# A change to a kernel

A Trainium2 kernel in raw Bass. Each change is traced through the code before it is run; then its result is given, and at the end why.

## The inputs

The reference program's inputs, by name, type and shape:

~~~text
L0_attn_x: float32 [32, 512, 256]
L0_attn_Wq: float32 [256, 256]
L0_attn_bq: float32 [256]
L0_attn_Wk: float32 [256, 256]
L0_attn_bk: float32 [256]
L0_attn_Wv: float32 [256, 256]
L0_attn_bv: float32 [256]
L0_attn_Wp: float32 [256, 256]
L0_attn_bp: float32 [256]
L0_attn_Wo: float32 [256, 256]
L0_attn_bo: float32 [256]
L0_attn_u: float32 [1, 16, 1, 16]
L0_attn_v: float32 [1, 16, 1, 16]
L0_ffn_gate_w: float32 [256, 8]
L0_ffn_w1: float32 [8, 256, 1024]
L0_ffn_w2: float32 [8, 1024, 256]
~~~

## The kernel

This version passes the check below. Parts that the changes do not touch are left out, as marked.

~~~python
from contextlib import ExitStack
import numpy as np
import concourse.bass as bass
from concourse import mybir
ALU = mybir.AluOpType
ACT = mybir.ActivationFunctionType
F32 = mybir.dt.float32
F32R = mybir.dt.float32r
BF16 = mybir.dt.bfloat16
U32 = mybir.dt.uint32
AX_X = mybir.AxisListType.X
P = 128
D = 256
DC = D // P
B = 32
S = 512
TT = S // P
H = 16
HD = D // H
NQ = 4
QH = H // NQ
COPIES = P // (QH * HD)
ROWS = COPIES * HD
NE = 8
F = 1024
FC = F // P
CAP = 2 * S // NE
HALF = B // 2
GB = 4
NG = B // GB
EPS = 1e-5
NEG = -3.0e38
SPLITS = ((0, 0), (0, 1), (1, 0))
def wait(eng, sem, value):
    if isinstance(value, int) and value <= 0:
        return
    eng.wait_ge(sem, value)
def wait_alone(eng, sem, value):
    wait(eng, sem, value)
    if not isinstance(value, int):
        eng.nop(nofuse=True)
def first_apart(eng, n, body):
    body(0)
    with eng.Fori(1, n) as i:
        body(i)
def ends_apart(eng, n, body):
    body(0)
    with eng.Fori(1, n - 1) as i:
        body(i)
    body(n - 1)
class Memory:
    def __init__(self, nc, ctx, phase):
        self.nc, self.ctx, self.phase = nc, ctx, phase
    def sb(self, name, shape, dt=F32):
        return self.ctx.enter_context(self.nc.sbuf_tensor(f"{self.phase}_{name}", shape, dt))
    def ps(self, name, shape):
        return self.ctx.enter_context(self.nc.psum_tensor(f"{self.phase}_{name}", shape, F32))
    def sem(self, name):
        return self.ctx.enter_context(self.nc.semaphore(f"{self.phase}_{name}"))
def shape_constants():
# ... lines 61 to 66 left out
    first_row = np.tile(np.repeat(np.arange(B, dtype=np.float32) * S, NE), (P, 1))
# ... lines 68 to 110 left out
                def body(i):
                    for s in range(2):
                        b = i * 2 + s
                        wait_alone(sp, normed, b + 1)
                        sp.dma_start(xn_d[bass.ds(b, 1)].rearrange("o (t p) d -> p (o t) d", p=P), xn[:, s]).then_inc(stored[s], 16)
                        wait_alone(sp, low, b + 1)
                        sp.dma_start(xt_d[bass.ds(b, 1)].rearrange("o p k c t -> p (o k) c t"), xts[:, s].bitcast(F32)).then_inc(stored[s], 16)
# ... lines 118 to 121 left out
            def _(pool):
                def body(i):
                    for s in range(2):
                        b = i * 2 + s
                        wait_alone(pool, normed, b - 1)
                        pool.dma_start(xin[:, s], x[bass.ds(b, 1)].rearrange("o (t p) d -> p (o t) d", p=P)).then_inc(x_in[s], 16)
                first_apart(pool, B // 2, body)
# ... lines 129 to 135 left out
                def low_part(b, s):
                    dve.wait_ge(high, b + 1)
                    dve.tensor_tensor(xts[:, s, 1], tp[:, s], xts[:, s, 0].bitcast(F32), ALU.subtract).then_inc(low, 1)
# ... lines 139 to 163 left out
                def keep_scores(b, s):
                    act.wait_ge(scored, b + 1)
                    act.activation(gate[:, bass.ds(b, 1)], gp[:, s:s + 1, 0:TT * NE].rearrange("p o (t e) -> p o t e", e=NE),
                                   ACT.Copy).then_inc(kept, 1)
                def body(i):
                    for s in range(2):
                        b = i * 2 + s
                        act.wait_ge(aggr, (b + 1) * TT)
                        act.activation(sd[:, s], mv[:, s, :, 1], ACT.Sqrt, bias=eps[:, :]).then_inc(root, 1)
                        act.wait_ge(turned, b + 1)
                        wait(act, stored[s], i * 32)
                        act.activation(xts[:, s, 0], tp[:, s], ACT.Copy).then_inc(high, 1)
                        if not (isinstance(i, int) and i == 0):
                            keep_scores(b - 2, s)
# ... lines 178 to 184 left out
                def scores(b, s):
                    pe.wait_ge(low, b + 1)
                    wait(pe, kept, b - 1)
                    for t in range(TT):
                        for k, (w, a) in enumerate(SPLITS):
                            for c in range(DC):
                                ins = pe.matmul(gp[:, s, t * NE:(t + 1) * NE], xts[:, s, a, c, t * P:(t + 1) * P],
                                                gws[:, w, c, :], start=(k == 0 and c == 0), stop=(k == 2 and c == DC - 1))
                    ins.then_inc(scored, 1)
                def body(i):
                    for s in range(2):
                        b = i * 2 + s
                        pe.wait_ge(normed, b + 1)
                        wait(pe, low, b - 1)
                        for c in range(DC):
                            for t in range(TT):
                                ins = pe.transpose(tp[:, s, c, t * P:(t + 1) * P], xn[:, s, t, c * P:(c + 1) * P], ident[:, :])
                        ins.then_inc(turned, 1)
                        if not (isinstance(i, int) and b == 0):
                            scores(b - 1, 1 - s)
                first_apart(pe, B // 2, body)
                scores(B - 1, 1)
def route_phase(nc, ident_d, first_row_d, gate, picks_d, probs_d, ffn_d):
    with ExitStack() as ctx:
# ... lines 209 to 240 left out
        with nc.Block() as block:
            @block.sync
            def _(sp):
                sp.dma_start(ident[:, :], ident_d).then_inc(const_in, 16)
                sp.dma_start(first_row[:, :], first_row_d).then_inc(const_in, 16)
                wait_alone(sp, cleared, 1)
                by_part = ffn_d.rearrange("(p c r) d -> p c (r d)", p=P, r=16)
                for c in range(B * S // P // 16):
                    sp.dma_start(by_part[:, c], zero[:, :]).then_inc(zeroed, 16)
                wait_alone(sp, picked, 2)
                sp.dma_start(picks_d, picks[:, :]).then_inc(stored, 16)
                sp.dma_start(probs_d, chosen[:, :]).then_inc(stored, 16)
                wait_alone(sp, stored, 32)
                wait_alone(sp, zeroed, 16 * (B * S // P // 16))
            @block.gpsimd
            def _(pool):
                pool.memset(zero[:, :], 0.0).then_inc(cleared, 1)
            @block.vector
            def _(dve):
# ... lines 260 to 275 left out
                for k in range(CAP // 8):
                    eight = slice(8 * k, 8 * k + 8)
                    src = rows if k == 0 else work
                    for h in range(2):
                        if k:
# ... lines 281 to 293 left out
                for k, (dst, other) in enumerate(((picks, first_row), (chosen, None))):
                    src = tb[:, k].rearrange("p h r -> p (h r)")
                    if other is not None:
                        dve.tensor_tensor(dst[:, :], src, other[:, :], ALU.add).then_inc(picked, 1)
                    else:
                        dve.tensor_copy(dst[:, :], src).then_inc(picked, 1)
            @block.scalar
            def _(act):
                act.wait_ge(step, 2)
                act.activation(p3, p3, ACT.Exp).then_inc(exped, 1)
# ... lines 304 to 317 left out
def attention_phase(nc, w, consts, xt_d, xs_d, att_d, sums_d):
    sin_d, ident_d, spread_d, is_low_d = consts
    LEAD = 5
    LAG = 2
    NX = 8
    NW = 4
    BH = 2 * H
    QUADS = 2 * NQ
    Q_AHEAD = 2
    K_AHEAD = 1
    ITERS = B // 2
    with ExitStack() as ctx:
# ... lines 330 to 396 left out
        def queries_at(kk, last):
            return kk // QH + Q_AHEAD if kk % QH == 0 and not (last and kk // QH + Q_AHEAD >= QUADS) else None
        def keys_at(kk, last):
            return kk // QH + K_AHEAD if kk % QH == 2 and not (last and kk // QH + K_AHEAD >= QUADS) else None
        def values_at(kk, last):
            half = {H - 3: 0, H - 1: 1}.get(kk % H)
            return (kk // H + 1, half) if half is not None and not (last and kk // H + 1 >= 2) else None
        def copies(weight):
            return weight.rearrange("p (h n) -> p h n", h=H).unsqueeze(2).to_broadcast([P, H, COPIES, HD])
        def of_copies(tile):
            return tile.rearrange("p q (j c n) -> p (q j) c n", j=QH, c=COPIES)
        def of_slot(kk):
            return kk % NX, kk // NX
        def of_head(kk):
            j = kk % QH
            return slice(j * ROWS, (j + 1) * ROWS)
        with nc.Block() as block:
# ... lines 414 to 424 left out
                def load_xt(b, s):
                    sp.dma_start(xt[:, s].bitcast(F32), xt_d[bass.ds(b, 1)].rearrange("o p k c t -> p (o k) c t")).then_inc(xt_in[s], 16)
                def write_x(i, kk):
                    slot, turn = of_slot(kk)
                    wait_alone(sp, x_out, (i * BH + kk + 1) * 2)
                    wait_alone(sp, x_shifted[slot], (i * (BH // NX) + turn) * 16)
                    sp.dma_start(xs_d[slot].rearrange("(p t c) -> p t c", t=TT, c=S + 1), xo[:, kk % NW]).then_inc(x_written[slot], 16)
                def read_x(i, kk):
                    slot, turn = of_slot(kk)
                    wait_alone(sp, x_written[slot], (i * (BH // NX) + turn + 1) * 16)
                    wait_alone(sp, t_full, (i * BH + kk - NX + 1) * TT)
                    sp.dma_start(shifted[:, slot], xs_d[slot][S:S + S * S].rearrange("(p t c) -> p t c", t=TT, c=S)).then_inc(x_shifted[slot], 16)
                def store_o(i, q):
                    wait_alone(sp, o_out, i * QUADS + q + 1)
                    at = bass.ds(i * 2 + q // NQ, 1)
                    dst = att_d[at].rearrange("o (q h v) t -> (o q) v h t", q=NQ, h=QH)
                    for t in range(TT):
                        sp.dma_start(dst[q % NQ, :, :, t * P:(t + 1) * P], osb[32 * t:32 * t + HD, q % 2]).then_inc(o_stored[q % 2], 16)
                    for t in range(TT):
                        row = 32 * t + HD
                        sp.dma_start(sums_d[at].rearrange("o (q h) t -> (o q) h t", q=NQ)[q % NQ:q % NQ + 1, :, t * P:(t + 1) * P],
                                     osb[row:row + 1, q % 2]).then_inc(o_stored[q % 2], 16)
# ... lines 447 to 478 left out
                def in_order(tile):
                    return tile.bitcast(F32).rearrange("p (q t) -> p t q", t=TT)
                def permute(i, g):
                    v = i * QUADS + g
                    wait_alone(pool, q_low, v * 2 + 2)
                    wait_alone(pool, x_full, (v - 1) * QH * 2)
                    for k in range(2):
                        pool.tensor_copy(qv[:, g % 2, k], in_order(qn[:, 1, k])).then_inc(qv_ready, 1)
                    wait_alone(pool, s_full, (v - 3) * QH * TT)
                    for k in range(2):
                        pool.tensor_copy(qu[:, g % 4, k], in_order(qn[:, 0, k])).then_inc(qu_ready, 1)
                for g in range(Q_AHEAD):
                    permute(0, g)
                def body(i):
                    last = isinstance(i, int) and i == ITERS - 1
                    for kk in range(0, BH, QH):
                        g = queries_at(kk, last)
                        if g is not None:
                            permute(i, g)
# ... lines 498 to 511 left out
                def q_highs(i, g):
                    v = i * QUADS + g
                    act.wait_ge(q_full, v + 1)
                    wait(act, qu_ready, v * 2)
                    for k, bias in enumerate((bias_u, bias_v)):
                        act.activation(qn[:, k, 0], mp[:, :], ACT.Identity, bias=bias[:, g % NQ:g % NQ + 1]).then_inc(q_high, 1)
                def k_highs(i, g):
                    v = i * QUADS + g
                    act.wait_ge(k_full, v + 1)
                    wait(act, s_full, (v - 1) * QH * TT)
                    act.activation(kd[:, g % 2], mp[:, :], ACT.Identity, bias=low_k[:, 0, g % NQ:g % NQ + 1], scale=is_low[:, 0:1]).then_inc(k_high, 1)
                def x_evacuate(i, kk, half):
                    if half == 0 and not (isinstance(i, int) and i * BH + kk < NW):
                        slot, turn = of_slot(kk - NW)
                        act.wait_ge(x_written[slot], (i * (BH // NX) + turn + 1) * 16)
                    act.wait_ge(x_full, (i * BH + kk) * 2 + half + 1)
                    act.activation(xo[:, kk % NW, 2 * half:2 * half + 2, 1:S + 1], xp[:, :, :], ACT.Copy).then_inc(x_out, 1)
                def exponential(i, kk, t):
                    act.wait_ge(added, (i * BH + kk) * TT + t + 1)
                    act.activation(shifted[:, kk % NX, t], shifted[:, kk % NX, t], ACT.Exp, bias=mn[:, kk % NX, t:t + 1],
                                   scale=-1.0).then_inc(exp_done, 1)
                def t_evacuate(i, kk):
                    n = i * BH + kk
                    act.wait_ge(t_full, (n + 1) * TT)
                    wait(act, o_full, n)
                    act.activation(pt[:, TT - 1], tp[:, 1], ACT.Copy).then_inc(t_out_act, 1)
                def o_evacuate(i, q):
                    u = i * QUADS + q
                    act.wait_ge(o_full, (u + 1) * QH)
                    wait(act, o_stored[q % 2], (u - q % 2) * (TT * 16))
                    act.activation(osb[:, q % 2].rearrange("p h t -> p (h t)"), op[:, :], ACT.Copy).then_inc(o_out, 1)
# ... lines 543 to 582 left out
            def _(dve):
# ... lines 584 to 590 left out
                dve.wait_ge(set_up, 4)
                def less_high(part, bias, high, bank=mp):
                    return dve.scalar_tensor_tensor(part, bank[:, :], bias, high.bitcast(F32), ALU.add, ALU.subtract)
                for p in range(NQ):
                    dve.wait_ge(p_hi, p + 1)
                    less_high(pos[:, p], bias_p[:, p:p + 1], pos[:, p], (mp, op)[p % 2]).then_inc(p_mix, 1)
                dve.wait_ge(set_hi, 3 * DC + 1)
                for c in range(DC):
                    for k, weight in enumerate((wq, wk)):
                        dve.tensor_tensor(of_copies(weight[:, 1, c]), copies(wst[:, k, c]), of_copies(weight[:, 0, c]).bitcast(F32),
                                          ALU.subtract).then_inc(set_up, 1)
                dve.tensor_tensor(wv[:, 1], wst[:, 2], wv[:, 0].bitcast(F32), ALU.subtract).then_inc(set_up, 1)
                dve.wait_ge(set_up, SET_UP)
                def q_lows(i, g):
                    v = i * QUADS + g
                    dve.wait_ge(q_high, v * 2 + 2)
                    for k, bias in ((1, bias_v), (0, bias_u)):
                        less_high(qn[:, k, 1], bias[:, g % NQ:g % NQ + 1], qn[:, k, 0]).then_inc(q_low, 1)
                def k_mixes(i, g):
                    dve.wait_ge(k_high, i * QUADS + g + 1)
                    less_high(kd[:, g % 2], bias_k[:, g % NQ:g % NQ + 1], kd[:, g % 2]).then_inc(k_mix, 1)
                def stage_v(i, bb, half):
                    b = i * 2 + bb
                    dve.wait_ge(v_full, b * 2 + half + 1)
                    wait(dve, o_full, (b - 1) * H)
                    dve.tensor_tensor(val[:, bb % 2, 2 * half:2 * half + 2, :, 0:HD],
                                      mp[:, :].rearrange("p (t h v) -> p t h v", t=2, h=H),
                                      bv[:, :].rearrange("p (h v) -> p h v", h=H).unsqueeze(1).to_broadcast([P, 2, H, HD]),
                                      ALU.add).then_inc(v_ready, 1)
                def add(i, kk, t):
                    n = i * BH + kk
                    if t == 0:
                        slot, turn = of_slot(kk)
                        wait_alone(dve, x_shifted[slot], (i * (BH // NX) + turn + 1) * 16)
                    wait_alone(dve, s_full, n * TT + t + 1)
                    dve.tensor_tensor_reduce(out=shifted[:, kk % NX, t], in0=sp_[:, t % 2], in1=shifted[:, kk % NX, t], scale=-0.25,
                                             scalar=-NEG, op0=ALU.add, op1=ALU.min,
                                             accum_out=mn[:, kk % NX, t:t + 1]).then_inc(added, 1)
                def t_evacuate(i, kk, t):
                    n = i * BH + kk
                    dve.wait_ge(t_full, n * TT + t + 1)
                    if t == 0:
                        wait(dve, o_full, n)
                    dve.tensor_copy(pt[:, t], tp[:, t % 2]).then_inc(t_out_dve, 1)
                dve.wait_ge(ones_set, 2)
                stage_v(0, 0, 0)
                stage_v(0, 0, 1)
                q_lows(0, 0)
                k_mixes(0, 0)
                for g in range(1, Q_AHEAD):
                    q_lows(0, g)
                add(0, 0, 0)
                def body(i):
                    first = isinstance(i, int) and i == 0
                    last = isinstance(i, int) and i == ITERS - 1
                    for kk in range(BH):
                        queries, keys = queries_at(kk, last), keys_at(kk, last)
                        values = values_at(kk, last)
                        turning = not (first and kk < LAG)
                        add(i, kk, 1)
                        add(i, kk, 2)
                        if turning:
                            t_evacuate(i, kk - LAG, 0)
                            t_evacuate(i, kk - LAG, 1)
                        add(i, kk, 3)
                        if not (last and kk == BH - 1):
                            add(i, kk + 1, 0)
                        if keys is not None:
                            k_mixes(i, keys)
                        if queries is not None:
                            q_lows(i, queries)
                        if values:
                            stage_v(i, *values)
                        if turning:
                            t_evacuate(i, kk - LAG, 2)
                ends_apart(dve, ITERS, body)
                for k in range(LAG):
                    for t in range(TT - 1):
                        t_evacuate(ITERS, k - LAG, t)
            @block.tensor
            def _(pe):
                pe.wait_ge(const_in, 16 * CONST_LOADS)
                pe.matmul(tp[:, 0, 0:5 * NQ], spread[:, :], vectors[:, :, :].rearrange("p k q -> p (k q)"), start=True, stop=True).then_inc(spread_out, 1)
                pe.wait_ge(set_hi, DC)
                for q in range(NQ):
                    wait(pe, p_mix, q - 1)
                    for c in range(DC):
                        ins = pe.matmul((mp, op)[q % 2][:, :], wpd[:, c, q, :], sinus[:, c, :], start=(c == 0), stop=(c == DC - 1))
                    ins.then_inc(p_full, 1)
                pe.wait_ge(set_up, SET_UP)
                pe.wait_ge(p_mix, NQ)
                def project(weight, g, sem):
                    s = g // NQ % 2
                    for k, (wi, xi) in enumerate(SPLITS):
                        for c in range(DC):
                            ins = pe.matmul(mp[:, :], weight[:, wi, c, g % NQ, :], xt[:, s, xi, c, :],
                                            start=(k == 0 and c == 0), stop=(k == 2 and c == DC - 1))
                    ins.then_inc(sem, 1)
                def project_q(i, g, k_done, v_done):
                    pe.wait_ge(xt_in[g // NQ % 2], (i + g // QUADS + 1) * 16)
                    wait(pe, k_mix, i * QUADS + k_done)
                    wait(pe, v_ready, i * 4 + v_done)
                    project(wq, g, q_full)
                def project_k(i, g, q_done, v_done):
                    pe.wait_ge(q_low, (i * QUADS + q_done) * 2)
                    wait(pe, v_ready, i * 4 + v_done)
                    project(wk, g, k_full)
                def project_v(i, bb, half, q_done, k_done):
                    s = bb % 2
                    wait(pe, q_low, (i * QUADS + q_done) * 2)
                    wait(pe, k_mix, i * QUADS + k_done)
                    wait(pe, v_ready, (i * 2 + bb) * 2 + half)
                    for t in range(2):
                        tok = (2 * half + t) * P
                        for k, (wi, xi) in enumerate(SPLITS):
                            for c in range(DC):
                                ins = pe.matmul(mp[:, t * D:(t + 1) * D], xt[:, s, xi, c, tok:tok + P], wv[:, wi, c, :],
                                                start=(k == 0 and c == 0), stop=(k == 2 and c == DC - 1))
                    ins.then_inc(v_full, 1)
                def position(i, kk, t, part):
                    n = i * BH + kk
                    if part == 0:
                        if t == 0:
                            pe.wait_ge(qv_ready, (i * QUADS + kk // QH + 1) * 2)
                        if t % 2 == 0:
                            wait(pe, x_out, n * 2 + t // 2)
                    rows = of_head(kk)
                    ins = pe.matmul(xp[:, t % 2, :], qv[rows, kk // QH % 2, part, t], pos[rows, kk // QH % NQ, :],
                                    start=(part == 0), stop=(part == 1))
                    if part == 1 and t % 2:
                        ins.then_inc(x_full, 1)
                def content(i, kk, t, part):
                    n = i * BH + kk
                    if part == 0:
                        if t == 0:
                            pe.wait_ge(qu_ready, (i * QUADS + kk // QH + 1) * 2)
                            pe.wait_ge(k_mix, i * QUADS + kk // QH + 1)
                        wait(pe, added, n * TT + t - 1)
                    rows = of_head(kk)
                    ins = pe.matmul(sp_[:, t % 2, :], qu[rows, kk // QH % 4, part, t], kd[rows, kk // QH % 2, :],
                                    start=(part == 0), stop=(part == 1))
                    if part == 1:
                        ins.then_inc(s_full, 1)
                def scores(i, kk, half, last):
                    ahead = not (last and kk + LEAD >= BH)
                    for t in (2 * half, 2 * half + 1):
                        ck, ct = (kk, t + 1) if t < TT - 1 else (kk + 1, 0)
                        more = not (last and ck >= BH)
                        for part in range(2):
                            if more:
                                content(i, ck, ct, part)
                            if ahead:
                                position(i, kk + LEAD, t, part)
                def turn(i, kk, c):
                    n = i * BH + kk
                    pe.wait_ge(exp_done, (n + 1) * TT)
                    if c == 1:
                        wait(pe, t_out_act, n)
                    else:
                        wait(pe, t_out_dve, n * (TT - 1) + max(c - 1, 0))
                    for t in range(TT):
                        ins = pe.transpose(tp[:, c % 2, t * P:(t + 1) * P], shifted[:, kk % NX, t, c * P:(c + 1) * P], ident[:, :])
                    ins.then_inc(t_full, 1)
                def times_values(i, kk):
                    n = i * BH + kk
                    pe.wait_ge(v_ready, (i * 2 + kk // H + 1) * 2)
                    if kk % QH == 0:
                        wait(pe, o_out, i * QUADS + kk // QH)
                    for c in range(TT):
                        if c < TT - 1:
                            pe.wait_ge(t_out_dve, n * (TT - 1) + c + 1)
                        else:
                            pe.wait_ge(t_out_act, n + 1)
                        for t in range(TT):
                            ins = pe.matmul(op[32 * t:32 * t + HD + 1, kk % QH * P:(kk % QH + 1) * P], val[:, kk // H % 2, c, kk % H, :],
                                            pt[:, c, t * P:(t + 1) * P], start=(c == 0), stop=(c == TT - 1))
                    ins.then_inc(o_full, 1)
                pe.wait_ge(xt_in[0], 16)
                project_v(0, 0, 0, 0, 0)
                project_v(0, 0, 1, 0, 0)
                project_q(0, 0, 0, 2)
                project_k(0, 0, 1, 2)
                for g in range(1, Q_AHEAD):
                    project_q(0, g, 1, 2)
                for k in range(LEAD):
                    for t in range(TT):
                        position(0, k, t, 0)
                        position(0, k, t, 1)
                content(0, 0, 0, 0)
                content(0, 0, 0, 1)
                def body(i):
                    first = isinstance(i, int) and i == 0
                    last = isinstance(i, int) and i == ITERS - 1
                    for kk in range(BH):
                        queries, keys = queries_at(kk, last), keys_at(kk, last)
                        values = values_at(kk, last)
                        turning = not (first and kk < LAG)
                        q_done = kk // QH + Q_AHEAD + 1
                        if last:
                            q_done = min(q_done, QUADS)
                        v_done = 2 + 2 * (kk // H)
                        scores(i, kk, 0, last)
                        if not (first and kk < LAG + 1):
                            times_values(i, kk - LAG - 1)
                        if turning:
                            turn(i, kk - LAG, 0)
                            turn(i, kk - LAG, 1)
                        if keys is not None:
                            project_k(i, keys, q_done, v_done)
                        if queries is not None:
                            project_q(i, queries, kk // QH + K_AHEAD, v_done)
                        if values:
                            project_v(i, *values, q_done, kk // QH + K_AHEAD + (kk % QH > 2))
                        scores(i, kk, 1, last)
                        if turning:
                            turn(i, kk - LAG, 2)
                            turn(i, kk - LAG, 3)
                ends_apart(pe, ITERS, body)
                times_values(ITERS, -LAG - 1)
                for k in range(LAG):
                    for t in range(TT):
                        turn(ITERS, k - LAG, t)
                    times_values(ITERS, k - LAG)
CONST_LOADS = 4 + 4 + 5 + 1
SET_UP = 4 + 2 * DC + 1
def ffn_phase(nc, w1, w2, ident_d, xn_d, picks_d, probs_d, ffn_d, sums_d, inv_d):
    with ExitStack() as ctx:
        m = Memory(nc, ctx, "ffn")
        ident = m.sb("ident", [P, P])
        picks = m.sb("picks", [P, B, NE], U32)
        probs = m.sb("probs", [P, B, NE])
        w1s = m.sb("w1s", [P, DC, F])
        w2s = m.sb("w2s", [P, FC, D])
        w1p = m.sb("w1p", [P, 2, DC, F], F32R)
        w2p = m.sb("w2p", [P, 2, FC, D], F32R)
        xg = m.sb("xg", [P, 2, GB, D])
        xp = m.sb("xp", [P, 2, 2, DC, GB * CAP], F32R)
        hf = m.sb("hf", [P, 2, S])
        hp = m.sb("hp", [P, 2, 2, FC, S], F32R)
        ys = m.sb("ys", [P, 2, GB, D])
        sums = m.sb("sums", [P, B * H * S // P])
        up = m.ps("up", [P, 4, S])
        yp = m.ps("yp", [P, 2, S])
        tx = m.ps("tx", [P, DC, GB * CAP])
        lists_in = m.sem("lists_in")
        sums_in = m.sem("sums_in")
        inverted = m.sem("inverted")
        inv_stored = m.sem("inv_stored")
        w1_in = m.sem("w1_in")
        w2_in = m.sem("w2_in")
        w1_high = m.sem("w1_high")
        w1_low = m.sem("w1_low")
        w2_high = m.sem("w2_high")
        w2_low = m.sem("w2_low")
        x_in = [m.sem(f"x_in{s}") for s in range(2)]
        x_turned = m.sem("x_turned")
        x_high = m.sem("x_high")
        x_low = m.sem("x_low")
        up_full = m.sem("up_full")
        h_high = m.sem("h_high")
        h_full = m.sem("h_full")
        h_low = m.sem("h_low")
        y_full = m.sem("y_full")
        y_out = m.sem("y_out")
        y_stored = [m.sem(f"y_stored{s}") for s in range(2)]
        with nc.Block() as block:
            @block.sync
            def _(sp):
                def load_w(e):
                    wait_alone(sp, w1_low, e)
                    sp.dma_start(w1s[:, :, :], w1[bass.ds(e, 1)].rearrange("o (c p) f -> p (o c) f", p=P)).then_inc(w1_in, 16)
                    wait_alone(sp, w2_low, e)
                    sp.dma_start(w2s[:, :, :], w2[bass.ds(e, 1)].rearrange("o (c p) d -> p (o c) d", p=P)).then_inc(w2_in, 16)
                sp.dma_start(ident[:, :], ident_d).then_inc(lists_in, 16)
                sp.dma_start(picks[:, :, :].rearrange("p b e -> p (b e)"), picks_d).then_inc(lists_in, 16)
                sp.dma_start(probs[:, :, :].rearrange("p b e -> p (b e)"), probs_d).then_inc(lists_in, 16)
                load_w(0)
                flat = "b (g h) t -> (b g) (h t)"
                sp.dma_start(sums[:, :], sums_d.rearrange(flat, g=P // B)).then_inc(sums_in, 16)
                sp.wait_ge(inverted, 1)
                sp.dma_start(inv_d.rearrange(flat, g=P // B), sums[:, :]).then_inc(inv_stored, 16)
                load_w(1)
                with sp.Fori(2, NE) as e:
                    load_w(e)
                sp.wait_ge(inv_stored, 16)
            @block.gpsimd
            def _(pool):
                wait_alone(pool, lists_in, 48)
                def gather(t):
                    e, g = t // NG, t % NG
                    wait_alone(pool, x_turned, t - 1)
                    for k in range(GB):
                        pool.indirect_dma_start(xg[:, g % 2, k], None, xn_d,
                                                bass.IndirectOffsetOnAxis(ap=picks[:, g * GB + k, e:e + 1], axis=0)
                                                ).then_inc(x_in[g % 2], 16)
                def scatter(t):
                    e, g = t // NG, t % NG
                    for k in range(GB):
                        wait_alone(pool, y_out, t * GB + k + 1)
                        pool.indirect_dma_start(ffn_d, bass.IndirectOffsetOnAxis(ap=picks[:, g * GB + k, e:e + 1], axis=0),
                                                ys[:, g % 2, k], None, compute_op=ALU.add).then_inc(y_stored[g % 2], 16)
                gather(0)
                gather(1)
                for t in range(NE * NG):
                    if t + 2 < NE * NG:
                        gather(t + 2)
                    if t:
                        scatter(t - 1)
                scatter(NE * NG - 1)
                for s in range(2):
                    wait_alone(pool, y_stored[s], NE * NG // 2 * GB * 16)
            @block.scalar
            def _(act):
                def split_w(stage, parts, arrived, done, used, e, when):
                    act.wait_ge(arrived, (e + 1) * 16)
                    wait(act, used, when)
                    act.activation(parts[:, 0], stage[:, :, :], ACT.Copy).then_inc(done, 1)
                def split_x(e, g):
                    t = e * NG + g
                    act.wait_ge(x_turned, t + 1)
                    wait(act, up_full, (t - 1) * FC)
                    act.activation(xp[:, g % 2, 0], tx[:, :, :], ACT.Copy).then_inc(x_high, 1)
                def body(e):
                    last = isinstance(e, int) and e == NE - 1
                    split_w(w1s, w1p, w1_in, w1_high, up_full, e, e * (NG * FC))
                    for g in range(NG):
                        t = e * NG + g
                        for f in range(FC):
                            act.wait_ge(up_full, t * FC + f + 1)
                            if f == 0:
                                wait(act, y_full, (t - 1) * GB)
                            act.activation(hp[:, g % 2, 0, f], up[:, f % 4], ACT.Gelu_apprx_tanh).then_inc(h_high, 1)
                            wait(act, h_low, t * FC + f - 1)
                            act.activation(hf[:, f % 2], up[:, f % 4], ACT.Gelu_apprx_tanh).then_inc(h_full, 1)
                            if f == 2 and not (last and g == NG - 1):
                                split_x(e, g + 1)
                        if g == 0:
                            split_w(w2s, w2p, w2_in, w2_high, y_full, e, e * (NG * GB))
                split_x(0, 0)
                ends_apart(act, NE, body)
            @block.vector
            def _(dve):
                def split_x(e, g):
                    t = e * NG + g
                    dve.wait_ge(x_high, t + 1)
                    dve.tensor_tensor(xp[:, g % 2, 1], tx[:, :, :], xp[:, g % 2, 0].bitcast(F32), ALU.subtract).then_inc(x_low, 1)
                def y_evacuate(e, g, k):
                    t = e * NG + g
                    dve.wait_ge(y_full, t * GB + k + 1)
                    if k == 0:
                        wait(dve, y_stored[g % 2], (e * (NG // 2) + g // 2) * (GB * 16))
                    prob = probs[:, g % NG * GB + k, bass.ds(e + g // NG, 1)]
                    dve.tensor_scalar(ys[:, g % 2, k], yp[:, k % 2, 0:D], prob, None, ALU.mult).then_inc(y_out, 1)
                def body(e):
                    first = isinstance(e, int) and e == 0
                    last = isinstance(e, int) and e == NE - 1
                    dve.wait_ge(w1_high, e + 1)
                    dve.tensor_tensor(w1p[:, 1], w1s[:, :, :], w1p[:, 0].bitcast(F32), ALU.subtract).then_inc(w1_low, 1)
                    for g in range(NG):
                        t = e * NG + g
                        for f in range(FC):
                            dve.wait_ge(h_full, t * FC + f + 1)
                            dve.tensor_tensor(hp[:, g % 2, 1, f], hf[:, f % 2], hp[:, g % 2, 0, f].bitcast(F32),
                                              ALU.subtract).then_inc(h_low, 1)
                            if f == 2 and not (last and g == NG - 1):
                                split_x(e, g + 1)
                            if f % 2 and not (first and g == 0):
                                y_evacuate(e, g - 1, f // 2)
                        if g == 0:
                            dve.wait_ge(w2_high, e + 1)
                            dve.tensor_tensor(w2p[:, 1], w2s[:, :, :], w2p[:, 0].bitcast(F32), ALU.subtract).then_inc(w2_low, 1)
                        if g == 1 and first:
                            dve.wait_ge(sums_in, 16)
                            dve.reciprocal(sums[:, :], sums[:, :]).then_inc(inverted, 1)
                dve.wait_ge(lists_in, 48)
                split_x(0, 0)
                ends_apart(dve, NE, body)
                for k in range(GB):
                    y_evacuate(NE, -1, k)
            @block.tensor
            def _(pe):
                def down(e, g, k, half):
                    t = e * NG + g
                    if half == 0:
                        if k == 0:
                            pe.wait_ge(h_low, (t + 1) * FC)
                            pe.wait_ge(w2_low, e + (1 if g >= 0 else 0))
                        wait(pe, y_out, t * GB + k - 1)
                    for f in range(4 * half, 4 * half + 4):
                        for s, (hi, wi) in enumerate(SPLITS):
                            ins = pe.matmul(yp[:, k % 2, 0:D], hp[:, g % 2, hi, f, k * CAP:(k + 1) * CAP], w2p[:, wi, f, :],
                                            start=(f == 0 and s == 0), stop=(f == FC - 1 and s == 2))
                    if half == 1:
                        ins.then_inc(y_full, 1)
                def turn(e, g):
                    t = e * NG + g
                    pe.wait_ge(x_in[g % 2], (e * (NG // 2) + g // 2 + 1) * (GB * 16))
                    wait(pe, x_low, t)
                    for c in range(DC):
                        for k in range(GB):
                            ins = pe.transpose(tx[:, c, k * CAP:(k + 1) * CAP], xg[:, g % 2, k, c * P:(c + 1) * P], ident[:, :])
                    ins.then_inc(x_turned, 1)
# ... lines 993 to 1016 left out
def combine_phase(nc, x, Wo, bo, ffn_d, att_d, inv_d, out):
    NB = 4
# ... lines 1019 to 1059 left out
            def _(pool):
                pool.wait_ge(const_in, 32)
                def body(i):
                    for s in range(NB):
                        b = i * NB + s
                        wait_alone(pool, b_in[s], (i + 1) * 80)
                        pool.tensor_tensor(att[:, s], att[:, s], inv[:, s], ALU.mult).then_inc(divided, 1)
                        wait_alone(pool, a_out, (b - NB + 1) * 2)
                        pool.tensor_tensor(xb[:, s], xi[:, s], bob[:, :].unsqueeze(1).to_broadcast([P, TT, D]), ALU.add).then_inc(biased, 1)
                first_apart(pool, B // NB, body)
            @block.vector
            def _(dve):
                def body(i):
                    for s in range(NB):
                        b = i * NB + s
                        dve.wait_ge(biased, b + 1)
                        wait(dve, stored[s], i * 16)
                        for k in range(2):
                            dve.wait_ge(a_full, b * 2 + k + 1)
                            dve.tensor_tensor(res[:, s, 2 * k:2 * k + 2], ap[:, s % 2, k], xb[:, s, 2 * k:2 * k + 2], ALU.add).then_inc(a_out, 1)
                        dve.wait_ge(a_out, b * 2 + 2)
                        dve.wait_ge(rounded, b + 1)
                        dve.tensor_tensor(res[:, s], res[:, s], ffn[:, s], ALU.add).then_inc(summed, 1)
# ... lines 1083 to 1085 left out
                def store(b, s):
                    act.wait_ge(summed, b + 1)
                    act.dma_start(out[bass.ds(b, 1)].rearrange("o (p t) d -> p (o t) d", p=P), res[:, s]).then_inc(stored[s], 16)
                def body(i):
                    first = isinstance(i, int)
                    for s in range(NB):
                        b = i * NB + s
                        act.wait_ge(b_in[s], (i + 1) * 80)
                        wait(act, summed, b - NB + 1)
                        act.activation(ffn[:, s], acc[:, s], ACT.Copy).then_inc(rounded, 1)
                        if not (first and s == 0):
                            store(b - 1, (s - 1) % NB)
# ... lines 1098 to 1104 left out
                def body(i):
                    for s in range(NB):
                        b = i * NB + s
                        pe.wait_ge(divided, b + 1)
                        wait(pe, a_out, (b - 1) * 2)
                        for k in range(2):
                            for t in range(2):
                                tok = (2 * k + t) * P
                                for c in range(DC):
                                    ins = pe.matmul(ap[:, s % 2, k, t], att[:, s, c, tok:tok + P], wo[:, c], start=(c == 0), stop=(c == DC - 1))
                            ins.then_inc(a_full, 1)
                first_apart(pe, B // NB, body)
def build(nc, x, Wq, bq, Wk, bk, Wv, bv, Wp, bp, Wo, bo, u, v, gate_w, w1, w2, out):
    names = ("sinusoid", "ident", "first_row", "spread", "is_low")
    c = {n: nc.inline_tensor(a, name=f"const_{n}").ap() for n, a in zip(names, shape_constants())}
    xn_d = nc.dram_tensor("xn_d", [B * S, D], F32).ap()
    xt_d = nc.dram_tensor("xt_d", [B, P, 2, DC, S], F32).ap()
    picks_d = nc.dram_tensor("picks_d", [P, B * NE], U32).ap()
    probs_d = nc.dram_tensor("probs_d", [P, B * NE], F32).ap()
    ffn_d = nc.dram_tensor("ffn_d", [B * S, D], F32).ap()
    xs_d = nc.dram_tensor("xs_d", [8, S * (S + 1)], F32).ap()
    att_d = nc.dram_tensor("att_d", [B, D, S], F32).ap()
    sums_d = nc.dram_tensor("sums_d", [B, H, S], F32).ap()
    inv_d = nc.dram_tensor("inv_d", [B, H, S], F32).ap()
    with nc.sbuf_tensor("gate_scores", [P, B, TT, NE], F32) as gate:
# ... lines 1130 to 1136 left out
_INS = ["L0_attn_x", "L0_attn_Wq", "L0_attn_bq", "L0_attn_Wk", "L0_attn_bk", "L0_attn_Wv", "L0_attn_bv", "L0_attn_Wp",
        "L0_attn_bp", "L0_attn_Wo", "L0_attn_bo", "L0_attn_u", "L0_attn_v", "L0_ffn_gate_w", "L0_ffn_w1", "L0_ffn_w2"]
_OUTS = [((B, S, D), "float32")]
def kernel(**inputs):
# ... lines 1141 to 1146 left out
    for name in _INS:
        a = _np.ascontiguousarray(inputs[name])
        arrays[f"in_{name}_dram"] = a
        args.append(nc.dram_tensor(f"in_{name}_dram", a.shape, _mybir.dt.from_np(a.dtype), kind="ExternalInput").ap())
    for i, (shape, dtype) in enumerate(_OUTS):
        dt = _mybir.dt.from_np(_np.dtype(dtype))
        args.append(nc.dram_tensor(f"out_{i}_dram", shape, dt, kind="ExternalOutput").ap())
# ... lines 1154 to 1158 left out
~~~

## The check

Each version is built for the chip and then run in the instruction-level simulator with its race detector on. The run must end, and the outputs must be finite and agree with the reference within bounds. A version can fail by a data race, a semaphore race, a deadlock, NaN or inf, wrong values, a read of memory that it has not written, or a refusal by the build. The simulator fills memory that was never written with NaN and refuses most reads of bytes that still belong to an earlier tile.

## Change 1, to the kernel above

~~~diff
--- before.py
+++ after.py
@@ -788,7 +788,7 @@
                         q_done = kk // QH + Q_AHEAD + 1
                         if last:
                             q_done = min(q_done, QUADS)
-                        v_done = 2 + 2 * (kk // H)
+                        v_done = 2 + 2 * (kk // H) + (1 if values_at(kk - 1, last) else 0)
                         scores(i, kk, 0, last)
                         if not (first and kk < LAG + 1):
                             times_values(i, kk - LAG - 1)
~~~

### Trace

1. The diff has one hunk, in the PE `body` of `attention_phase`. `v_done` gains 1 whenever `values_at(kk - 1, last)` is truthy. It feeds `project_k(i, keys, q_done, v_done)` and `project_q(i, queries, ..., v_done)`, where it sets the target of `wait(pe, v_ready, i * 4 + v_done)`. Semaphore: `v_ready`. Bank protected: `mp`. No buffer, shape, slot or operand changes.

2. When is the new term 1? `values_at` uses `{H - 3: 0, H - 1: 1}.get(kk % H)` with H = 16, so it is non-None at residues 13 and 15, and returns a tuple `(kk // H + 1, half)`. A two-element tuple is truthy whatever it holds.
   - kk = 14: argument 13 gives (1, 0); v_done = 3.
   - kk = 16: argument 15 gives (1, 1); v_done = 2 + 2 + 1 = 5.
   - kk = 30: argument 29 gives (2, 0) when not last; v_done = 5. When last, `kk // H + 1 >= 2` makes it None; v_done = 4.
   - kk = 0: argument -1. In Python -1 % 16 = 15, so half = 1; -1 // 16 + 1 = 0, so the result is (0, 1), truthy, also when last. v_done = 3.

3. Which of these values reach a wait? `queries_at` is non-None at kk % 4 == 0, so kk = 0 and kk = 16 use `v_done` in `project_q` (in the last iteration kk = 16 gives 4 + 2 = 6 < 8, still issued). `keys_at` is non-None at kk % 4 == 2, so kk = 14 uses it, and kk = 30 too unless last.

4. Is kk = 14 satisfiable? With i = 0 the target is 3. `project_v(0, 1, 0, ...)` was issued on PE at kk = 13, raising `v_full` to 3, and DVE issues `stage_v(0, 1, 0)` at its own kk = 13, raising `v_ready` to 3. PE at kk = 14 comes after that projection, so the target has a producer whose input is already issued. This is the case the edit aims at: a wait for the half just projected before `mp` is overwritten. The same reasoning covers kk = 30: target 5, with the half projected at kk = 29 as the fifth. Both close.

5. Is kk = 0 satisfiable with i = 0? Before `body(0)` PE issues `project_v(0, 0, 0, 0, 0)` and `project_v(0, 0, 1, 0, 0)`, so `v_full` is 2. DVE issues `stage_v(0, 0, 0)` and `stage_v(0, 0, 1)`, each with `.then_inc(v_ready, 1)`, so `v_ready` reaches 2. At kk = 0 `queries` = 0 + 2 = 2, and `project_q(0, 2, 1, 3)` runs `wait(pe, v_ready, 0 * 4 + 3)`. The value 3 is a positive int, so the helper does emit `eng.wait_ge(sem, 3)`.

6. Who could supply the third increment? The next `stage_v` on DVE is at kk = 13, and begins `dve.wait_ge(v_full, b * 2 + half + 1)` with b = 1, half = 0: `v_full` >= 3. That third `v_full` comes from `project_v` at PE kk = 13, later in the same PE stream that is standing at kk = 0. PE waits on DVE, and DVE waits on PE. The engine's pull-ahead, by the Trainium skill's TensorE page, moves only weight loads; matmuls stay in program order, so no later projection overtakes the wait.

7. Could an unprinted line add to `v_ready`? Some of `attention_phase` is left out. The printed counts agree on two increments per batch: `times_values` waits `(i * 2 + kk // H + 1) * 2`, and `project_v` waits `(i * 2 + bb) * 2 + half`. The `val` fill has its own semaphore, `ones_set`. An extra increment would make `project_v(0, 0, 1)` pass its wait for 1 before the first half was read.

8. Remaining place, kk = 16 with i = 0: target 5, while four halves have been projected by then. The fifth is projected at kk = 29. It would be the same cycle, but it is met later. In later iterations kk = 0 asks for i * 4 + 3 when i * 4 + 2 halves exist: again short by one.

9. Could something else fail earlier? The hunk only raises wait targets, so no ordering is lost, no new increment meets a wait, and nothing is read earlier. `project_q` at kk = 0 lies on the straight path of `body(0)`, independent of timing. Forecast: PE stops at `v_ready` >= 3 in the first trip of the attention loop, the other engines run out of input, and the run hangs on every schedule. The kk = 16 wait ranks second.

Verdict before the run: it deadlocks (chance of passing: 2 in 100).

### Result

The version deadlocked.

~~~text
DeadlockException: Deadlock detected!
simulate(): machine quiescent with 27 timeline(s) still parked — deadlock:
  core 0 I-2263: parked on SemWait { wait: SyncWait { sync_type: semaphore, id: 142, ant_name: Some("att_q_low"), wait_mode: sem_ge_imm, wait_value: Some(6), wait_reg: None }, receive_overhead_ns: 8 }
  core 0 I-2607: parked on SemWait { wait: SyncWait { sync_type: semaphore, id: 140, ant_name: Some("att_q_full"), wait_mode: sem_ge_imm, wait_value: Some(3), wait_reg: None }, receive_overhead_ns: 4 }
  core 0 I-5086: parked on SemWait { wait: SyncWait { sync_type: semaphore, id: 168, ant_name: Some("att_s_full"), wait_mode: sem_ge_imm, wait_value: Some(4), wait_reg: None }, receive_overhead_ns: 7 }
  core 0 I-7564: parked on SemWait { wait: SyncWait { sync_type: semaphore, id: 147, ant_name: Some("att_v_ready"), wait_mode: sem_ge_imm, wait_value: Some(3), wait_reg: None }, receive_overhead_ns: 29 }
[cut]
~~~

## Trying a fix

Steps 5 and 6: `att_v_ready` parked at 3 is `project_q` at kk = 0; `att_q_full` 3, `att_q_low` 6 and `att_s_full` 4 follow from it; the rest is cut. The repair must drop the term at kk = 0 and 16 (step 8), where `2 + 2 * (kk // H)` already counts both halves.

~~~diff
--- before.py
+++ after.py
@@ -789,5 +789,5 @@
                         if last:
                             q_done = min(q_done, QUADS)
-                        v_done = 2 + 2 * (kk // H) + (1 if values_at(kk - 1, last) else 0)
+                        v_done = 2 + 2 * (kk // H) + (1 if kk % H and values_at(kk - 1, last) else 0)
                         scores(i, kk, 0, last)
                         if not (first and kk < LAG + 1):
~~~

The targets at kk = 0 and 16 return to 2 and 4, halves already projected. The extra 1 stays at kk = 14 (3) and, unless last, kk = 30 (5). Those halves are projected at kk = 13 and 29, and `stage_v` follows DVE work that needs nothing later from PE. The next half is projected after the wait, so its increment cannot race it. The new risk is a stricter wait in the rolled loop, where `i * 4 + 3` also matches the count. Chance of passing: 96 in 100.

The patched version passed the check.

The run confirms that the cycle at kk = 0 is gone and that kk = 16 asks for no half too many; the patched version was not run on a chip. The patch cures the fault and keeps the term at kk = 14 and 30. It gives up no overlap that the code shows: `times_values` already implies those two waits. Hence the pass does not prove them needed. No other printed target needs mending.

## Why change 1 failed

The rule that decides it comes from the code: a `wait_ge` target must be reachable from increments whose producers do not sit behind that same wait.

Before the change, `2 + 2 * (kk // H)` counted only halves projected earlier. At kk = 14, `times_values(i, 11)` already needed `t_evacuate(i, 11, 2)`, which DVE issues after `stage_v`, so `mp` had been read.

A chip would hang too, since the semaphore cannot reach the target (not run).

The trace in hindsight. Steps 2, 5 and 6 decided it, and they hold. Recounted, the targets for i = 0 in the failing version are 3, 3, 5 and 5 for kk = 0, 14, 16 and 30; the last iteration adds `i * 4` and has no such wait at kk = 30, since `keys_at(30, last)` is None there.

Step 6 follows DVE to its `v_full` wait at kk = 13, but DVE stops sooner, at `add(0, 0, 3)`, the only printed wait on `s_full` with that target. The cycle is the same.

Step 7 partly rests on left-out lines: that `ones_set` belongs to the `val` fill is likely, not shown. The result settles its doubt about an extra increment before kk = 0.

The wait that step 4 calls the aim of the edit holds, but it adds no order.

To carry over. When a wait target is made to depend on a schedule function of the previous index, evaluate that function at index 0 and at each wrap. Modulo and floor division of -1 can name a step that never ran, and every raised target must be counted against the increments whose producers do not depend on that same wait.
